# A change to a kernel

A Trainium2 kernel in Tile. Each change is traced through the code before it is run; then its result is given, and at the end why.

## The reference

~~~python
import numpy as np
import jax
import jax.numpy as jnp
def _softmax(x, axis=-1):
    return jax.nn.softmax(x, axis=axis)
def _gelu(x):
    return jax.nn.gelu(x, approximate=True)
def _silu(x):
    return jax.nn.silu(x)
def _sigmoid(x):
    return jax.nn.sigmoid(x)
def _layernorm(x, axis=-1, eps=1e-05):
    m = jnp.mean(x, axis=axis, keepdims=True)
    v = jnp.var(x, axis=axis, keepdims=True)
    return (x - m) / jnp.sqrt(v + eps)
def _scatter_add(tgt, idx, src, axis=0):
    return tgt.at[idx].add(src)
def _segment_sum(src, seg, n):
    return jax.ops.segment_sum(src, seg, n)
kernel_name = 'mk_xattn_ffn_d1_seqx_r4_0defcc'
def setup_inputs(seed: int=0):
    np.random.seed(seed)
    _w = jnp.asarray
    def _rec_inputs():
        import jax
        import jax.numpy as jnp
        _rk = jax.random.key(seed)
        x = 7.22e-05 + 1 * jax.random.normal(jax.random.fold_in(_rk, 1), (64, 128, 256), jnp.float32)
        _lenS = 128 - jax.random.randint(jax.random.fold_in(_rk, 7), (64,), 0, max(1, 128 // 4) + 1, jnp.int32)
        _lenS2 = 128 - jax.random.randint(jax.random.fold_in(_rk, 8), (64,), 0, max(1, 128 // 4) + 1, jnp.int32)
        _ctx_768P = jax.random.normal(jax.random.fold_in(_rk, 11), (64, 16, 192), jnp.float32)
        _ctx_768c = jax.random.dirichlet(jax.random.fold_in(_rk, 511), 0.3 * jnp.ones((16,), jnp.float32), (64, 128))
        _ctx_768t = jnp.einsum('bsk,bkd->bsd', _ctx_768c, _ctx_768P)
        _ctx_768t = _ctx_768t * jax.lax.rsqrt(jnp.mean(jnp.square(_ctx_768t)) + 1e-12) * 0.953939
        ctx_768 = -0.000191848 + 0.999787 * (_ctx_768t + 0.3 * jax.random.normal(jax.random.fold_in(_rk, 611), (64, 128, 192), jnp.float32))
        return (x, ctx_768)
    x, ctx_768 = _rec_inputs()
    def _L0_xattn_setup():
        import jax, jax.numpy as jnp
        import numpy as np
        HEADS = 16
        DIM_HEAD = 64
        QUERY_DIM = 256
        CONTEXT_DIM = 192
        INNER = HEADS * DIM_HEAD
        SCALE = DIM_HEAD ** (-0.5)
        key = jax.random.key(seed)
        ks = jax.random.split(key, 7)
        B, Sq, Skv = (4, 512, 512)
        x = jax.random.normal(ks[0], (B, Sq, QUERY_DIM), dtype=jnp.float32)
        context = jax.random.normal(ks[1], (B, Skv, CONTEXT_DIM), dtype=jnp.float32)
        w_q = jax.random.normal(ks[2], (QUERY_DIM, INNER), dtype=jnp.float32) / np.sqrt(QUERY_DIM)
        w_k = jax.random.normal(ks[3], (CONTEXT_DIM, INNER), dtype=jnp.float32) / np.sqrt(CONTEXT_DIM)
        w_v = jax.random.normal(ks[4], (CONTEXT_DIM, INNER), dtype=jnp.float32) / np.sqrt(CONTEXT_DIM)
        w_o = jax.random.normal(ks[5], (INNER, QUERY_DIM), dtype=jnp.float32) / np.sqrt(INNER)
        b_o = jax.random.normal(ks[6], (QUERY_DIM,), dtype=jnp.float32) * 0.02
        return {'x': x, 'context': context, 'w_q': w_q, 'w_k': w_k, 'w_v': w_v, 'w_o': w_o, 'b_o': b_o}
    _L0_xattn_all = _L0_xattn_setup()
    _L0_xattn_in = {k: v for k, v in _L0_xattn_all.items() if k in ('w_q', 'w_k', 'w_v', 'w_o', 'b_o')}
    del _L0_xattn_all
    def _L0_ffn_setup():
        import jax, jax.numpy as jnp
        import numpy as np
        B, T, D, H, E = (4, 512, 256, 512, 8)
        TOP_K = int(E * 0.25)
        key = jax.random.key(seed)
        ks = jax.random.split(key, 6)
        x = jax.random.normal(ks[0], (B, T, D), dtype=jnp.float32)
        gate = jax.random.normal(ks[1], (D, E), dtype=jnp.float32)
        W1 = jax.random.normal(ks[2], (E, D, H), dtype=jnp.float32) * D ** (-0.5)
        b1 = jnp.zeros((E, H), dtype=jnp.float32)
        W2 = jax.random.normal(ks[3], (E, H, D), dtype=jnp.float32) * H ** (-0.5)
        b2 = jnp.zeros((E, D), dtype=jnp.float32)
        return {'x': x, 'gate': gate, 'W1': W1, 'b1': b1, 'W2': W2, 'b2': b2}
    _L0_ffn_all = _L0_ffn_setup()
    _L0_ffn_in = {k: v for k, v in _L0_ffn_all.items() if k in ('gate', 'W1', 'b1', 'W2', 'b2')}
    del _L0_ffn_all
    return {'x': x, 'ctx_768': ctx_768, 'L0_xattn_w_q': _L0_xattn_in['w_q'], 'L0_xattn_w_k': _L0_xattn_in['w_k'], 'L0_xattn_w_v': _L0_xattn_in['w_v'], 'L0_xattn_w_o': _L0_xattn_in['w_o'], 'L0_xattn_b_o': _L0_xattn_in['b_o'], 'L0_ffn_gate': _L0_ffn_in['gate'], 'L0_ffn_W1': _L0_ffn_in['W1'], 'L0_ffn_b1': _L0_ffn_in['b1'], 'L0_ffn_W2': _L0_ffn_in['W2'], 'L0_ffn_b2': _L0_ffn_in['b2']}
def reference(x, ctx_768, L0_xattn_w_q, L0_xattn_w_k, L0_xattn_w_v, L0_xattn_w_o, L0_xattn_b_o, L0_ffn_gate, L0_ffn_W1, L0_ffn_b1, L0_ffn_W2, L0_ffn_b2):
    import jax
    import jax.numpy as jnp
    def _L0_xattn_ref(x, context, w_q, w_k, w_v, w_o, b_o):
        import jax, jax.numpy as jnp
        import numpy as np
        HEADS = 16
        DIM_HEAD = 64
        QUERY_DIM = 256
        CONTEXT_DIM = 192
        INNER = HEADS * DIM_HEAD
        SCALE = DIM_HEAD ** (-0.5)
        B, Sq, _ = x.shape
        Skv = context.shape[1]
        q = (x @ w_q).reshape(B, Sq, HEADS, DIM_HEAD).transpose(0, 2, 1, 3)
        k = (context @ w_k).reshape(B, Skv, HEADS, DIM_HEAD).transpose(0, 2, 1, 3)
        v = (context @ w_v).reshape(B, Skv, HEADS, DIM_HEAD).transpose(0, 2, 1, 3)
        sim = jnp.einsum('bhid,bhjd->bhij', q, k) * SCALE
        attn = jax.nn.softmax(sim, axis=-1)
        out = jnp.einsum('bhij,bhjd->bhid', attn, v)
        out = out.transpose(0, 2, 1, 3).reshape(B, Sq, INNER)
        return out @ w_o + b_o
    def _L0_ffn_ref(x, gate, W1, b1, W2, b2):
        import jax, jax.numpy as jnp
        import numpy as np
        B, T, D, H, E = (4, 512, 256, 512, 8)
        TOP_K = int(E * 0.25)
        raw_gate = jax.nn.softmax(jnp.einsum('btd,de->bte', x, gate), axis=-1)
        topk_scores, topk_idx = jax.lax.top_k(raw_gate, TOP_K)
        mask = jax.nn.one_hot(topk_idx, E, dtype=raw_gate.dtype).sum(axis=-2)
        gate_topk = mask * raw_gate
        gate_topk = gate_topk / jnp.maximum(gate_topk.sum(axis=-1, keepdims=True), 1e-12)
        h = jax.nn.relu(jnp.einsum('btd,edh->beth', x, W1) + b1[None, :, None, :])
        expert_out = jnp.einsum('beth,ehd->betd', h, W2) + b2[None, :, None, :]
        out = jnp.einsum('bte,betd->btd', gate_topk, expert_out)
        return out
    x = x + _L0_xattn_ref(_layernorm(x, axis=-1), ctx_768, L0_xattn_w_q, L0_xattn_w_k, L0_xattn_w_v, L0_xattn_w_o, L0_xattn_b_o)
    x = x + _L0_ffn_ref(_layernorm(x, axis=-1), L0_ffn_gate, L0_ffn_W1, L0_ffn_b1, L0_ffn_W2, L0_ffn_b2)
    return x
_drawn_inputs = setup_inputs
def setup_inputs(seed=0):
    import zlib
    import numpy as np
    out = dict(_drawn_inputs(seed))
    spreads = {'L0_ffn_b1': (0.0, 0.1), 'L0_ffn_b2': (0.0, 0.1)}
    factors = {}
    for name, (base, spread) in spreads.items():
        noise = np.random.default_rng([zlib.crc32(name.encode()), seed]).standard_normal(out[name].shape)
        drawn = base * np.exp(spread * noise) if base else spread * noise
        out[name] = jnp.asarray(drawn.astype(out[name].dtype))
    for name, factor in factors.items():
        out[name] = (out[name] * factor).astype(out[name].dtype)
    return out
~~~

## The kernel

This version passes the check below.

~~~python
from contextlib import ExitStack
import concourse.bass as bass
import concourse.tile as tile
from concourse import mybir
from concourse.bass import ts
from concourse.masks import make_identity
from concourse._compat import with_exitstack
F32 = mybir.dt.float32
FR = mybir.dt.float32r
BF = mybir.dt.bfloat16
I32 = mybir.dt.int32
AF = mybir.ActivationFunctionType
ALU = mybir.AluOpType
AX = mybir.AxisListType
PSUM = bass.MemoryType.PSUM
TB = 384
class Side:
    PAUSE = "pause"
    def __init__(self, pieces):
        self.pieces, self.stage, self.waits, self.done = pieces, None, False, False
    def step(self):
        got = next(self.pieces, None)
        self.waits = got == self.PAUSE
        if got is None:
            self.done = True
        elif isinstance(got, str) and not self.waits:
            self.stage = got
        return got
    def spare(self):
        if self.done or self.stage is not None or self.waits:
            return 0
        got = self.step()
        return got if isinstance(got, float) else 0
    def finish(self):
        while not self.done and self.stage is None:
            self.step()
    def run(self, stage):
        self.finish()
        assert self.stage == stage, (self.stage, stage)
        self.stage = None
        self.step()
@with_exitstack
def xattn_moe_kernel(
    ctx: ExitStack,
    tc: tile.TileContext,
    x: bass.AP,
    context: bass.AP,
    w_q: bass.AP,
    w_k: bass.AP,
    w_v: bass.AP,
    w_o: bass.AP,
    b_o: bass.AP,
    gate: bass.AP,
    W1: bass.AP,
    b1: bass.AP,
    W2: bass.AP,
    b2: bass.AP,
    out: bass.AP,
):
    nc = tc.nc
    P = 128
    B, S, D = x.shape
    C = context.shape[2]
    INNER = w_q.shape[1]
    DH = 64
    E, _, H = W1.shape
    G = 4
    NG = B // G
    T = G * S
    ND = D // P
    CB = C - P
    NI = INNER // P
    NH = H // P
    SCALE = DH ** -0.5
    EPS = 1e-5
    NTOK = B * S
    AHEAD = T + TB
    REG = NTOK - T + AHEAD
    NB = (2 * NTOK + E * (TB - 1)) // TB
    NBU = 2 * NTOK // TB + E // 2
    NBA = 7
    NT = TB // P
    assert NB % 2 == NBU % 2 and AHEAD % P == 0
    RW = D + E + 1
    TOK = D + E
    keep = ctx.enter_context(tc.tile_pool(name="keep", bufs=1))
    slots = nc.dram_tensor("slots", (E * REG + TB, RW), F32, kind="Internal").ap()
    ident = keep.tile([P, P], F32, name="ident")
    make_identity(nc, ident)
    b1T = keep.tile([P, NH, E], F32, name="b1T")
    free = keep.tile([P, E], F32, name="free")
    for e in range(E):
        nc.gpsimd.memset(free[:, e : e + 1], float(e * REG))
    empty = keep.tile([P, NT, RW], F32, name="empty")
    nc.gpsimd.memset(empty, 0.0)
    def empties():
        emptyi = keep.tile([P, NT], I32, name="emptyi")
        nc.gpsimd.iota(emptyi, pattern=[[P, NT]], base=NTOK, channel_multiplier=1)
        nc.vector.tensor_copy(empty[:, :, TOK], emptyi)
        nc.sync.dma_start(out=slots[E * REG :].rearrange("(i p) d -> p i d", p=P), in_=empty)
        nc.sync.dma_start(out=out[NTOK:].rearrange("(i p) d -> p i d", p=P), in_=empty[:, :, 0:D])
    small = ctx.enter_context(tc.tile_pool(name="small", bufs=2))
    rows = ctx.enter_context(tc.tile_pool(name="rows", bufs=1))
    order = keep.tile([P, G, E], F32, name="order")
    for e in range(E):
        nc.gpsimd.memset(order[:, :, e : e + 1], float(E - e))
    ones = keep.tile([P, P], BF, name="ones")
    nc.vector.memset(ones, 1.0)
    tri = keep.tile([P, P], BF, name="tri")
    nc.gpsimd.affine_select(
        out=tri, in_=ones, pattern=[[1, P]], compare_op=ALU.is_gt, fill=0.0, base=0, channel_multiplier=-1
    )
    toki = rows.tile([P, NG * G], I32, tag="nT", name="toki")
    nc.gpsimd.iota(toki, pattern=[[P, NG * G]], base=0, channel_multiplier=1)
    tok = keep.tile([P, NG * G], F32, name="tok")
    nc.vector.tensor_copy(tok, toki)
    half = keep.tile([P, G], F32, name="half")
    nc.gpsimd.memset(half, -0.5)
    QP = P // 4
    wg = keep.tile([P, ND, QP], F32, name="wg")
    nc.gpsimd.memset(wg, 0.0)
    def layernorm(xs, dst, name):
        mv = small.tile([P, G, 2], F32, tag="mv", name=f"mv_{name}")
        st = small.tile([P, G, 6], F32, tag="st", name=f"st_{name}")
        for t in range(G):
            nc.vector.bn_stats(st[:, t], xs[:, t, :])
            yield 0.35
        for t in range(G):
            nc.vector.bn_aggr(mv[:, t, :], st[:, t])
        yield 0.4
        rs = small.tile([P, G], F32, tag="rs", name=f"rs_{name}")
        nc.vector.tensor_scalar(rs, mv[:, :, 1], EPS, None, ALU.add)
        nc.gpsimd.tensor_tensor(rs, rs, half, ALU.pow)
        yield Side.PAUSE
        for t in range(G):
            nc.vector.tensor_scalar(
                dst[:, t, 0:D], xs[:, t, :], mv[:, t, 0:1], rs[:, t : t + 1], ALU.subtract, ALU.mult
            )
            yield 0.35
    def flat(p):
        return p.rearrange("p t s -> p (t s)")
    scaled = []
    def best(g, n, score, hot):
        m = small.tile([P, G], F32, tag="m", name=f"m{n}_{g}")
        nc.vector.tensor_reduce(m, score, AX.X, ALU.max)
        yield 0.23
        key = small.tile([P, G, E], F32, tag="key", name=f"key{n}_{g}")
        nc.vector.tensor_tensor(key, score, m.unsqueeze(2).to_broadcast([P, G, E]), ALU.is_equal)
        yield 0.23
        nc.vector.tensor_tensor(key, key, order, ALU.mult)
        yield 0.23
        km = small.tile([P, G], F32, tag="km", name=f"km{n}_{g}")
        nc.vector.tensor_reduce(km, key, AX.X, ALU.max)
        yield 0.23
        nc.vector.tensor_tensor(hot, key, km.unsqueeze(2).to_broadcast([P, G, E]), ALU.is_equal)
        yield 0.23
    def dispatch(g, xs):
        yield "out"
        nc.scalar.dma_start(
            out=out[g * T : (g + 1) * T].rearrange("(t p) d -> p t d", p=P), in_=xs
        )
        row = rows.tile([P, G, RW], F32, tag="row", name=f"row_{g}")
        yield from layernorm(xs, row, f"f{g}")
        nc.vector.tensor_copy(row[:, :, TOK], tok[:, ts(g, G)])
        yield "normalised"
        nT = rows.tile([P, ND, T], F32, tag="nT", name=f"nT_{g}")
        for c in range(ND):
            pt = ps_tr.tile([P, G, P], F32, tag="tr", name=f"np_{g}_{c}")
            for t in range(G):
                nc.tensor.transpose(pt[:, t, :], row[:, t, ts(c, P)], ident)
            (nc.scalar.copy if c == 0 else nc.vector.tensor_copy)(nT[:, c], flat(pt))
        yield "logits"
        pl = ps_mm.tile([P, T // 2], F32, tag="mm", name=f"pl_{g}")
        for h in range(2):
            for c in range(ND):
                nc.tensor.matmul(
                    pl[ts(2 * h + c, QP)], wg[:, c], nT[:, c, ts(h, T // 2)], start=True, stop=True
                )
        lg = nT[:, 0, 0 : T // 2]
        nc.scalar.copy(lg, pl)
        yield "turned"
        pg = ps_mm.tile([P, 2, P], F32, tag="mm", name=f"pg_{g}")
        for k in range(2):
            nc.tensor.transpose(pg[:, k], lg[:, ts(k, P)], ident)
        yield Side.PAUSE
        raw = small.tile([P, G, E], F32, tag="praw", name=f"praw_{g}")
        pgv = pg.rearrange("p k (h c e) -> p h k e c", h=2, c=ND)
        for h in range(2):
            nc.vector.tensor_reduce(raw[:, ts(h, 2)], pgv[:, h, :, 0:E], AX.X, ALU.add)
        yield 0.23
        m = small.tile([P, G], F32, tag="gm", name=f"gm_{g}")
        nc.vector.tensor_reduce(m, raw, AX.X, ALU.max)
        yield 0.23
        nc.vector.tensor_tensor(raw, raw, m.unsqueeze(2).to_broadcast([P, G, E]), ALU.subtract)
        yield "exp"
        nc.scalar.activation(raw, raw, AF.Exp)
        yield Side.PAUSE
        s = small.tile([P, G], F32, tag="gs", name=f"gs_{g}")
        nc.vector.tensor_reduce(s, raw, AX.X, ALU.add)
        yield 0.23
        nc.vector.reciprocal(s, s)
        yield 0.23
        nc.vector.tensor_tensor(raw, raw, s.unsqueeze(2).to_broadcast([P, G, E]), ALU.mult)
        yield 0.23
        hot1 = small.tile([P, G, E], F32, tag="hot1", name=f"hot1_{g}")
        yield from best(g, 1, raw, hot1)
        rest = small.tile([P, G, E], F32, tag="rest", name=f"rest_{g}")
        nc.vector.scalar_tensor_tensor(rest, hot1, -2.0, raw, ALU.mult, ALU.add)
        yield 0.23
        hot2 = small.tile([P, G, E], F32, tag="hot2", name=f"hot2_{g}")
        yield from best(g, 2, rest, hot2)
        both = small.tile([P, G + 1, E], BF, tag="both", name=f"both_{g}")
        nc.gpsimd.memset(both[:, G], 0.0)
        nc.vector.tensor_tensor(both[:, 0:G], hot1, hot2, ALU.add)
        yield "places"
        pr = ps_mm.tile([P, G + 1, E], F32, tag="mm", name=f"pr_{g}")
        nc.tensor.matmul(pr, tri, both, start=True, stop=False)
        for t in range(1, G + 1):
            last = t == G
            nc.tensor.matmul(pr[:, t:, :], ones, both[:, : G + 1 - t, :], start=False, stop=last)
        yield Side.PAUSE
        slot = small.tile([P, G, E], F32, tag="slot", name=f"slot_{g}")
        nc.vector.tensor_tensor(
            slot, pr[:, 0:G, :], free.unsqueeze(1).to_broadcast([P, G, E]), ALU.add
        )
        nc.vector.tensor_tensor(free, pr[:, G, :], free, ALU.add)
        yield 0.3
        sel = small.tile([P, 2, G], F32, tag="sel", name=f"sel_{g}")
        nc.vector.tensor_tensor(raw, raw, both[:, 0:G], ALU.mult)
        nc.vector.tensor_tensor(hot1, hot1, slot, ALU.mult)
        yield 0.23
        nc.vector.tensor_reduce(s, raw, AX.X, ALU.add)
        nc.vector.tensor_reduce(sel[:, 0], hot1, AX.X, ALU.add)
        yield 0.23
        nc.vector.tensor_scalar(s, s, 1e-12, None, ALU.max)
        nc.vector.tensor_tensor(hot2, hot2, slot, ALU.mult)
        yield 0.23
        nc.vector.reciprocal(s, s)
        nc.vector.tensor_reduce(sel[:, 1], hot2, AX.X, ALU.add)
        yield 0.23
        nc.vector.tensor_tensor(
            row[:, :, D : D + E], raw, s.unsqueeze(2).to_broadcast([P, G, E]), ALU.mult
        )
        idx = small.tile([P, 2, G], I32, tag="idx", name=f"idx_{g}")
        nc.vector.tensor_copy(idx, sel)
        for k in range(2 * G):
            if k % 3 == 0 or g == NG - 1:
                yield "scatter"
            t, n = divmod(k, 2)
            with tc.issue_after(scaled[-1]):
                d = nc.gpsimd.indirect_dma_start(
                    out=slots,
                    out_offset=bass.IndirectOffsetOnAxis(ap=idx[:, n, t : t + 1], axis=0),
                    in_=row[:, t, :],
                    in_offset=None,
                )
            tc.add_to_no_dep_group("dispatch", d.ins)
            tc.declare_no_dep(d.ins, group="dispatch", reason="each token and choice has its own slot")
            if g >= NG - 2:
                tc.add_to_no_dep_group("last", d.ins)
            if g == NG - 2:
                tc.declare_no_dep(d.ins, group="fill", reason="the empty slots are behind this group's")
    ps_mm = ctx.enter_context(tc.tile_pool(name="ps_mm", bufs=4, space=PSUM))
    ps_tr = ctx.enter_context(tc.tile_pool(name="ps_tr", bufs=2, space=PSUM))
    NK = -(-NTOK // TB)
    def numbered(meta, pattern, base, name):
        i = meta.tile([P] + [n for _, n in pattern], I32, tag="numbers", name=f"{name}i")
        nc.gpsimd.iota(i, pattern=pattern, base=base, channel_multiplier=0)
        f = meta.tile([P] + [n for _, n in pattern], F32, name=name)
        nc.vector.tensor_copy(f, i)
        return f
    def schedule(meta, n, count, begin, name):
        blk = numbered(meta, [[1, n], [0, E + 1]], 0, f"blk{name}")
        cum = meta.tile([P, E + 1], F32, name=f"cum{name}")
        nc.vector.memset(cum[:, 0:1], 0.0)
        nc.vector.tensor_copy(cum[:, 1:], count)
        yield 0.3
        for e in range(1, E):
            nc.vector.tensor_tensor(cum[:, e + 1 : e + 2], cum[:, e + 1 : e + 2], cum[:, e : e + 1], ALU.add)
            yield 0.2
        ge = meta.tile([P, n, E + 1], F32, name=f"ge{name}")
        nc.vector.tensor_tensor(ge, blk, cum.unsqueeze(1).to_broadcast([P, n, E + 1]), ALU.is_ge)
        yield 0.3
        hot = meta.tile([P, n, E], F32, name=f"hot{name}")
        nc.vector.tensor_tensor(hot, ge[:, :, 0:E], ge[:, :, 1:], ALU.subtract)
        shift = meta.tile([P, E], F32, name=f"shift{name}")
        nc.vector.scalar_tensor_tensor(shift, cum[:, 0:E], -float(TB), begin, ALU.mult, ALU.add)
        yield 0.3
        first = meta.tile([P, n, E], F32, name=f"first{name}")
        nc.vector.scalar_tensor_tensor(
            first, blk[:, :, 0:E], float(TB), shift.unsqueeze(1).to_broadcast([P, n, E]), ALU.mult, ALU.add
        )
        yield 0.3
        nc.vector.tensor_tensor(first, first, hot, ALU.mult)
        yield 0.3
        nos = meta.tile([P, 2, n], F32, name=f"nos{name}")
        nc.vector.tensor_reduce(nos[:, 0, :], first, AX.X, ALU.add)
        nc.vector.tensor_reduce(nos[:, 1, :], ge[:, :, 1:E], AX.X, ALU.add)
        yield 0.3
        nc.vector.scalar_tensor_tensor(
            nos[:, 0, :], ge[:, :, E], float(E * REG), nos[:, 0, :], ALU.mult, ALU.add
        )
        nosi = meta.tile([P, 2, n], I32, name=f"nosi{name}")
        nc.vector.tensor_copy(nosi, nos)
        plan[name] = hot, nosi
    def multiples(meta, base, op, name):
        lim = numbered(meta, [[REG, E], [TB, NK]], base, f"lim{name}")
        nc.vector.tensor_tensor(lim, lim, free.unsqueeze(2).to_broadcast([P, E, NK]), op)
        count = meta.tile([P, E], F32, name=f"count{name}")
        nc.vector.tensor_reduce(count, lim, AX.X, ALU.add)
        return count
    def full():
        plan["start"] = numbered(keep, [[REG, E]], 0, "start")
        yield Side.PAUSE
        count = multiples(keep, TB, ALU.is_le, "A")
        yield Side.PAUSE
        yield from schedule(keep, NBA, count, plan["start"], "A")
    plan = {}
    def prefill():
        freei = keep.tile([P, E], I32, name="freei")
        nc.vector.tensor_copy(freei, free)
        for e in range(E):
            r = nc.sync.value_load(freei[0:1, e : e + 1], min_val=e * REG, max_val=e * REG + NTOK - T)
            to = slots[bass.ds(r, AHEAD), :].rearrange("(i p) d -> p i d", p=P)
            for i in range(0, AHEAD // P, NT):
                n = min(NT, AHEAD // P - i)
                d = nc.sync.dma_start(out=to[:, i : i + n], in_=empty[:, 0:n])
                tc.add_to_no_dep_group("fill", d.ins)
                tc.declare_no_dep(d.ins, group="fill", reason="each expert has its own region, and each part its slots")
    def rest(meta):
        done = meta.tile([P, E], F32, name="done")
        nc.vector.tensor_reduce(done, plan["A"][0].rearrange("p n e -> p e n"), AX.X, ALU.add)
        count = multiples(meta, 0, ALU.is_lt, "B")
        total = meta.tile([P, 1], F32, name="total")
        nc.vector.tensor_reduce(total, count, AX.X, ALU.add)
        plan["used"] = meta.tile([P, 1], I32, name="used")
        nc.vector.tensor_copy(plan["used"], total)
        nc.vector.tensor_tensor(count, count, done, ALU.subtract)
        begin = meta.tile([P, E], F32, name="begin")
        nc.vector.scalar_tensor_tensor(begin, done, float(TB), plan["start"], ALU.mult, ALU.add)
        for _ in schedule(meta, NB - NBA, count, begin, "B"):
            pass
    def of(b, what):
        hot, nosi = plan["A" if b < NBA else "B"]
        return (hot if what == "hot" else nosi), (b if b < NBA else b - NBA)
    behind = []
    def numbers(b):
        nosi, k = of(b, "nosi")
        r = nc.sync.value_load(nosi[0:1, 0, k : k + 1], min_val=0, max_val=E * REG)
        e = nc.sync.value_load(nosi[0:1, 1, k : k + 1], min_val=0, max_val=E - 1)
        return r, e
    def fetch(b):
        with tc.issue_after(behind[-1]) if behind else ExitStack():
            r, e = numbers(b)
        w1 = wpool.tile([P, ND, H], F32, tag="w1", name=f"w1_{b}")
        nc.sync.dma_start(
            out=w1,
            in_=W1[bass.ds(e, 1)].rearrange("o (c p) h -> p (o c) h", p=P),
        )
        xb = bpool.tile([P, NT, RW], F32, tag="xb", name=f"xb_{b}")
        d = nc.sync.dma_start(out=xb, in_=slots[bass.ds(r, TB), :].rearrange("(p i) d -> p i d", i=NT))
        if b < NBA:
            tc.declare_no_dep(d.ins, group="last", reason="full blocks end before the last groups' slots")
            tc.declare_no_dep(d.ins, group="fill", reason="full blocks end before the empty slots")
        behind.append(d.ins)
        return xb, w1, e
    def fetch_second(b, e):
        w2 = wpool.tile([P, NH, D], F32, tag="w2", name=f"w2_{b}")
        nc.sync.dma_start(
            out=w2,
            in_=W2[bass.ds(e, 1)].rearrange("o (c p) d -> p (o c) d", p=P),
        )
        bb = wpool.tile([P, D], F32, tag="bb", name=f"bb_{b}", bufs=3)
        nc.sync.dma_start(out=bb, in_=b2[bass.ds(e, 1)].rearrange("o d -> (o d)").partition_broadcast(P))
        return w2, bb
    def split(hi, lo, src):
        nc.scalar.copy(hi, src)
        nc.vector.tensor_tensor(lo, src, hi.bitcast(F32), ALU.subtract)
    def prepare_first(b, xb, w1):
        x_hi = bpool.tile([P, ND, TB], FR, tag="x_hi", name=f"bx_hi_{b}")
        x_lo = bpool.tile([P, ND, TB], FR, tag="x_lo", name=f"bx_lo_{b}")
        w_hi = wpool.tile([P, ND, H], FR, tag="w1_hi", name=f"w1_hi_{b}")
        w_lo = wpool.tile([P, ND, H], FR, tag="w1_lo", name=f"w1_lo_{b}")
        bias = bpool.tile([P, NH], F32, tag="bias", name=f"bias_{b}")
        gt = bpool.tile([P, NT], F32, tag="gt", bufs=4, name=f"gt_{b}")
        tk = bpool.tile([P, NT], I32, tag="tk", bufs=4, name=f"tk_{b}")
        def parts():
            for c in range(ND):
                pt = ps_tr.tile([P, TB], F32, tag="tr", name=f"bxp_{b}_{c}")
                for t in range(NT):
                    nc.tensor.transpose(pt[:, ts(t, P)], xb[:, t, ts(c, P)], ident)
                split(x_hi[:, c], x_lo[:, c], pt)
                split(w_hi[:, c], w_lo[:, c], w1[:, c])
                if c == 0:
                    hot, k = of(b, "hot")
                    bs = bpool.tile([P, NH, E], F32, tag="bs", name=f"bs_{b}")
                    nc.vector.tensor_tensor(
                        bs, b1T, hot[:, k].unsqueeze(1).to_broadcast([P, NH, E]), ALU.mult
                    )
                    nc.vector.tensor_reduce(bias, bs, AX.X, ALU.add)
                if c == 1:
                    hot, k = of(b, "hot")
                    gs = bpool.tile([P, NT, E], F32, tag="gs", name=f"gs_{b}")
                    nc.vector.tensor_tensor(
                        gs, xb[:, :, D : D + E], hot[:, k].unsqueeze(1).to_broadcast([P, NT, E]), ALU.mult
                    )
                    nc.vector.tensor_reduce(gt, gs, AX.X, ALU.add)
                    nc.vector.tensor_copy(tk, xb[:, :, TOK])
                yield
        return (x_hi, x_lo, w_hi, w_lo, bias), (gt, tk), parts()
    def prepare_second(b, w2):
        w_hi = wpool.tile([P, NH, D], FR, tag="w2_hi", name=f"w2_hi_{b}")
        w_lo = wpool.tile([P, NH, D], FR, tag="w2_lo", name=f"w2_lo_{b}")
        def parts():
            for c in range(ND):
                half = ts(c, NH // ND)
                split(w_hi[:, half], w_lo[:, half], w2[:, half])
                yield
        return (w_hi, w_lo), parts()
    def first_layer(b, n, x_hi, x_lo, w_hi, w_lo, bias):
        ph = ps_mm.tile([P, TB], F32, tag="mm", name=f"ph_{b}_{n}")
        for c in range(ND):
            terms = [(w_hi, x_hi), (w_hi, x_lo), (w_lo, x_hi)]
            for k, (w, a) in enumerate(terms):
                nc.tensor.matmul(
                    ph, w[:, c, ts(n, P)], a[:, c], start=(c + k == 0), stop=(c == ND - 1 and k == 2)
                )
        h = hp.tile([P, TB], F32, tag="h", name=f"h_{b}_{n}")
        nc.scalar.activation(h, ph, AF.Relu, bias=bias[:, n : n + 1])
        h_hi = hp.tile([P, TB], FR, tag=f"h_hi{n}", name=f"h_hi_{b}_{n}")
        nc.scalar.activation(h_hi, ph, AF.Relu, bias=bias[:, n : n + 1])
        h_lo = hp.tile([P, TB], FR, tag=f"h_lo{n}", name=f"h_lo_{b}_{n}")
        nc.vector.tensor_tensor(h_lo, h, h_hi.bitcast(F32), ALU.subtract)
        return h_hi, h_lo
    def second_layer(b, t, hs, bb, w_hi, w_lo, gt, tk):
        y = bpool.tile([P, D], F32, tag="y", name=f"y_{b}_{t}", bufs=3)
        pool, tag = (ps_y, "y") if t < 2 else (ps_mm, "mm")
        py = pool.tile([P, D], F32, tag=tag, name=f"py_{b}_{t}")
        for n in range(NH):
            h_hi, h_lo = hs[n]
            terms = [(h_hi, w_hi), (h_hi, w_lo), (h_lo, w_hi)]
            for k, (a, w) in enumerate(terms):
                nc.tensor.matmul(
                    py, a[:, ts(t, P)], w[:, n], start=(n + k == 0), stop=(n == NH - 1 and k == 2)
                )
        nc.vector.tensor_tensor(y, py, bb, ALU.add)
        nc.gpsimd.tensor_tensor(y, y, gt[:, t : t + 1].to_broadcast([P, D]), ALU.mult)
        d = nc.gpsimd.indirect_dma_start(
            out=out,
            out_offset=bass.IndirectOffsetOnAxis(ap=tk[:, t : t + 1], axis=0),
            in_=y,
            in_offset=None,
            compute_op=ALU.add,
        )
        tc.add_to_no_dep_group(f"combine{b}", d.ins)
        tc.declare_no_dep(d.ins, group=f"combine{b}", reason="an expert has a token once")
    def experts(begin, end):
        behind.clear()
        got = {b: fetch(b) for b in range(begin, begin + 2)}
        w2, bb = fetch_second(begin, got[begin][2])
        first, gated, parts = prepare_first(begin, *got[begin][:2])
        yield
        for _ in parts:
            yield
        pend = None
        for b in range(begin, end):
            got.pop(b)
            if b + 2 < end:
                got[b + 2] = fetch(b + 2)
            second, parts2 = prepare_second(b, w2)
            if b + 1 < end:
                following, gated2, parts = prepare_first(b + 1, *got[b + 1][:2])
            hs = []
            for n in range(NH):
                hs.append(first_layer(b, n, *first))
                next(parts if n < ND else parts2, None)
                if pend is not None and n > 0:
                    second_layer(pend[0], n - 1, *pend[1:])
                yield
            pend = (b, hs, bb) + second + gated
            if b + 1 < end:
                w2, bb = fetch_second(b + 1, got[b + 1][2])
            first, gated = following, gated2
        for t in range(NT):
            second_layer(pend[0], t, *pend[1:])
    with ExitStack() as ctx1:
        const = ctx1.enter_context(tc.tile_pool(name="const", bufs=1))
        xpool = ctx1.enter_context(tc.tile_pool(name="xpool", bufs=2))
        one = ctx1.enter_context(tc.tile_pool(name="one", bufs=1))
        two = ctx1.enter_context(tc.tile_pool(name="two", bufs=2))
        early = ctx1.enter_context(ExitStack())
        inputs = early.enter_context(tc.tile_pool(name="inputs", bufs=1, side="right"))
        inputs2 = early.enter_context(tc.tile_pool(name="inputs2", bufs=2, side="right"))
        ps_sc = early.enter_context(tc.tile_pool(name="ps_sc", bufs=1, space=PSUM))
        AB = 2
        def load_x(g):
            xs = xpool.tile([P, G, D], F32, tag="x", name=f"x_{g}")
            nc.sync.dma_start(out=xs, in_=x[g * G : (g + 1) * G].rearrange("b p d -> p b d"))
            return xs
        def load_context(g):
            cs = inputs.tile([P, G, 2 * P], F32, tag="ctx", name=f"ctx_{g}")
            src = context[g * G : (g + 1) * G].rearrange("b p d -> p b d")
            nc.sync.dma_start(out=cs[:, :, 0:C], in_=src)
            nc.sync.dma_start(out=cs[:, :, C : C + CB], in_=src[:, :, P:C])
            return cs
        def halves(dst_hi, dst_lo, src, scale=1.0):
            nc.scalar.mul(dst_hi, src, scale)
            nc.vector.scalar_tensor_tensor(dst_lo, src, scale, dst_hi.bitcast(F32), ALU.mult, ALU.subtract)
        def weights(n, parts, scale=1.0):
            hi = inputs.tile([P, 2, INNER], FR, name=f"w{n}_hi")
            lo = inputs.tile([P, 2, INNER], FR, name=f"w{n}_lo")
            def columns():
                for k in range(2):
                    cols = ts(k, INNER // 2)
                    raw = two.tile([P, 2, INNER // 2], F32, tag="at", bufs=AB, name=f"w{n}_{k}")
                    for r, c, src in parts:
                        nc.sync.dma_start(out=raw[r, c], in_=src[:, cols])
                    yield
                    halves(hi[:, :, cols], lo[:, :, cols], raw, scale)
                    yield
            return (hi, lo), columns()
        def query_weights():
            return weights("q", [(slice(0, P), c, w_q[ts(c, P)]) for c in range(ND)], SCALE)
        def context_weights(n, w):
            lower, upper = slice(0, CB), slice(CB, P)
            return weights(n, [(slice(0, P), 0, w[0:P]), (lower, 1, w[P:C]), (upper, 1, w[P:C])])
        def output_weights():
            hi = const.tile([P, NI, D], FR, name="wo_hi")
            lo = const.tile([P, NI, D], FR, name="wo_lo")
            wov = w_o.rearrange("(c p) n -> p c n", p=P)
            for c in range(2):
                raw = two.tile([P, NI // 2, D], F32, tag="at", bufs=AB, name=f"wo_{c}")
                nc.sync.dma_start(out=raw, in_=wov[:, ts(c, NI // 2)])
                halves(hi[:, ts(c, NI // 2)], lo[:, ts(c, NI // 2)], raw)
            return hi, lo
        def first_bias():
            b1r = const.tile([E * NH, P], F32, name="b1r")
            nc.sync.dma_start(out=b1r, in_=b1.rearrange("e (c p) -> (e c) p", p=P))
            b1p = ps_mm.tile([P, E, NH], F32, tag="mm", name="b1p")
            nc.tensor.transpose(b1p.rearrange("p e n -> p (e n)"), b1r, ident[: E * NH, : E * NH])
            nc.vector.tensor_copy(b1T, b1p.rearrange("p e n -> p n e"))
        turned = []
        def context_side(g):
            cs = cin.pop(g)
            pt = ps_tr.tile([P, G, P], F32, tag="tr", name=f"cap_{g}")
            for t in range(G):
                nc.tensor.transpose(pt[:, t, :], cs[:, t, 0:P], ident)
            a_hi = inputs2.tile([P, T], FR, tag="ca_hi", name=f"ca_hi_{g}")
            nc.scalar.copy(a_hi, flat(pt))
            a_lo = inputs2.tile([P, T], FR, tag="ca_lo", name=f"ca_lo_{g}")
            nc.vector.tensor_tensor(a_lo, flat(pt), a_hi.bitcast(F32), ALU.subtract)
            pt = ps_tr.tile([P, G, P], F32, tag="tr", name=f"cbp_{g}")
            for t in range(G):
                nc.tensor.transpose(pt[:, t, :], cs[:, t, P : 2 * P], ident)
            b = inputs2.tile([P, T], FR, tag="cb", name=f"cb_{g}")
            turned.append(nc.scalar.copy(b, flat(pt)).ins)
            nc.vector.tensor_tensor(b[CB:P], flat(pt)[CB:P], b.bitcast(F32)[CB:P], ALU.subtract)
            return a_hi, a_lo, b
        def normalised(g):
            xn = inputs.tile([P, G, D], F32, tag="xn", name=f"xn_{g}")
            return xn, Side(layernorm(xin[g], xn, f"a{g}"))
        def add_bias(g):
            with tc.issue_after(scaled[-1]):
                nc.gpsimd.tensor_tensor(xin[g], xin[g], bo.unsqueeze(1).to_broadcast([P, G, D]), ALU.add)
        def query_side(g, xn):
            hi = inputs.tile([P, ND, T], FR, tag="x_hi", name=f"x_hi_{g}")
            lo = inputs.tile([P, ND, T], FR, tag="x_lo", name=f"x_lo_{g}")
            def parts():
                for c in range(ND):
                    pt = ps_tr.tile([P, G, P], F32, tag="tr", name=f"xp_{g}_{c}")
                    for t in range(G):
                        nc.tensor.transpose(pt[:, t, :], xn[:, t, ts(c, P)], ident)
                    turned.append(nc.scalar.copy(hi[:, c], flat(pt)).ins)
                    nc.vector.tensor_tensor(lo[:, c], flat(pt), hi[:, c].bitcast(F32), ALU.subtract)
                    yield
            return (hi, lo), parts()
        def context_terms(c, w, cols_c, cols_w):
            a_hi, a_lo, b = c
            hi, lo = w
            return [
                (a_hi[:, cols_c], hi[:, 0, cols_w]),
                (a_lo[:, cols_c], hi[:, 0, cols_w]),
                (a_hi[:, cols_c], lo[:, 0, cols_w]),
                (b[:, cols_c], hi[:, 1, cols_w]),
                (b[0:CB, cols_c], lo[0:CB, 1, cols_w]),
            ]
        def values(g, n, t, c):
            u = n * G + t
            v = one.tile([P, 512], F32, tag=f"v{n}{t}", name=f"v_{g}_{n}_{t}")
            pv = ps_mm.tile([P, 512], F32, tag="mm", name=f"pv_{g}_{u}")
            terms = context_terms(c, wv, ts(t, P), ts(n, 512))
            for k, (a, w) in enumerate(terms):
                nc.tensor.matmul(pv, a, w, start=(k == 0), stop=(k == len(terms) - 1))
            if t%2==1:
                nc.vector.tensor_copy(v, pv)
            else:
                nc.scalar.copy(v, pv)
            vs[n, t] = v
        def project_queries(g, i, xT):
            hi, lo = xT
            pq = ps_mm.tile([P, T], F32, tag="mm", name=f"pq_{g}_{i}")
            terms = []
            for k in range(ND):
                terms += [
                    (wq_hi[:, k, ts(i, P)], hi[:, k]),
                    (wq_hi[:, k, ts(i, P)], lo[:, k]),
                    (wq_lo[:, k, ts(i, P)], hi[:, k]),
                ]
            for k, (w, a) in enumerate(terms):
                nc.tensor.matmul(pq, w, a, start=(k == 0), stop=(k == len(terms) - 1))
            q = inputs2.tile([P, 2, T], FR, tag="q", bufs=QB, name=f"q_{g}_{i}")
            nc.scalar.copy(q[:, 0], pq)
            nc.vector.tensor_tensor(q[:, 1], pq, q.bitcast(F32)[:, 0], ALU.subtract)
            qs = []
            for h in range(2):
                qs.append(inputs2.tile([P, T], FR, tag=f"qs{h}", bufs=SB, name=f"qs_{g}_{i}_{h}"))
                for u in range(2):
                    nc.sync.dma_start(out=qs[h].bitcast(F32)[ts(u, DH)], in_=q.bitcast(F32)[ts(h, DH), u])
            return qs
        def project_keys(g, i, c):
            pk = ps_mm.tile([P, T], F32, tag="mm", name=f"pk_{g}_{i}")
            terms = context_terms(c, wk, slice(0, T), ts(i, P))
            for k, (a, w) in enumerate(terms):
                nc.tensor.matmul(pk, w, a, start=(k == 0), stop=(k == len(terms) - 1))
            pkt = pk.rearrange("p (t k) -> p t k", k=S)
            k = inputs2.tile([P, G, 2, S], FR, tag="k", bufs=QB, name=f"k_{g}_{i}")
            nc.scalar.copy(k[:, :, 0], pkt)
            nc.vector.tensor_tensor(k[:, :, 1], pkt, k.bitcast(F32)[:, :, 0], ALU.subtract)
            ks = []
            for h in range(2):
                ks.append(inputs2.tile([P, G, 2, S], FR, tag=f"ks{h}", bufs=SB + 1, name=f"ks_{g}_{i}_{h}"))
                for u in range(2):
                    nc.sync.dma_start(out=ks[h].bitcast(F32)[ts(u, DH)], in_=k.bitcast(F32)[ts(h, DH)])
            return ks
        def scores(g, i, h, qs, ks):
            if h == 0:
                at[g * NI + i] = two.tile([P, 2, G, S], F32, tag="at", bufs=AB, name=f"at_{g}_{i}")
                sums[g * NI + i] = small.tile([P, 2, G], F32, tag="sm", name=f"sm_{g}_{i}")
            a = at[g * NI + i][:, h]
            sc = ps_sc.tile([P, G, 2, S], F32, tag="sc", name=f"sc_{g}_{i}_{h}")
            for t in range(G):
                nc.tensor.matmul(
                    sc[:, t].rearrange("p u k -> p (u k)"),
                    qs[h][:, ts(t, P)],
                    ks[h][:, t].rearrange("p u k -> p (u k)"),
                    start=True,
                    stop=True,
                )
            nc.scalar.copy(a, sc[:, :, 1])
            mx = small.tile([P, G], F32, tag="mx", name=f"mx_{g}_{i}_{h}")
            nc.vector.tensor_tensor(a, sc[:, :, 0], a, ALU.add)
            nc.vector.tensor_reduce(mx, a, AX.X, ALU.max, negate=True)
            return mx
        def weights_of(g, i, h, mx):
            a, sm = at[g * NI + i], sums[g * NI + i]
            for t in range(G):
                nc.scalar.activation(
                    a[:, h, t], a[:, h, t], AF.Exp, bias=mx[:, t : t + 1], accum_out=sm[:, h, t : t + 1]
                )
        def scale(g, i, h):
            a, sm = at[g * NI + i], sums[g * NI + i]
            rc = small.tile([P, G], F32, tag="rc", name=f"rc_{g}_{i}_{h}")
            nc.vector.reciprocal(rc, sm[:, h])
            d = nc.gpsimd.tensor_tensor(a[:, h], a[:, h], rc.unsqueeze(2).to_broadcast([P, G, S]), ALU.mult)
            scaled.append(d.ins)
        def turn(g, i, at):
            aT = []
            for h in range(2):
                pt = ps_tr.tile([P, G, S], F32, tag="tr", name=f"atp_{g}_{i}_{h}")
                for t in range(G):
                    nc.tensor.transpose(pt[:, t, :], at[:, h, t], ident)
                a = two.tile([P, G, S], F32, tag="aT", name=f"aT_{g}_{i}_{h}")
                turned.append(nc.scalar.copy(a, pt).ins)
                aT.append(a)
            return aT
        def mix(g, i, aT):
            col = i * P % 512
            po = ps_mm.tile([P, T], F32, tag="mm", name=f"av_{g}_{i}")
            for t in range(G):
                for h in range(2):
                    nc.tensor.matmul(
                        po[ts(h, DH), ts(t, P)],
                        vs[i * P // 512, t][:, col + h * DH : col + (h + 1) * DH],
                        aT[h][:, t, :],
                        start=True,
                        stop=True,
                    )
            hi = one.tile([P, T], FR, tag=f"o_hi{i % NO}", name=f"o_hi_{g}_{i}")
            nc.scalar.copy(hi, po)
            lo = one.tile([P, T], FR, tag=f"o_lo{i % NO}", name=f"o_lo_{g}_{i}")
            nc.vector.tensor_tensor(lo, po, hi.bitcast(F32), ALU.subtract)
            return hi, lo
        outputs = {}
        NO = 2
        def project(g, t, oT):
            po, first = outputs.get((g, t), (None, 0))
            for i in range(first, len(oT)):
                if i % NO == 0:
                    po = ps_mm.tile([P, D], F32, tag="mm", name=f"po_{g}_{t}_{i}")
                hi, lo = oT[i]
                terms = [(hi, wo_hi), (hi, wo_lo), (lo, wo_hi)]
                for k, (a, w) in enumerate(terms):
                    nc.tensor.matmul(
                        po, a[:, ts(t, P)], w[:, i], start=(i % NO + k == 0), stop=(i % NO == NO - 1 and k == 2)
                    )
                if i % NO == NO - 1:
                    nc.vector.tensor_tensor(xin[g][:, t, :], po, xin[g][:, t, :], ALU.add)
            outputs[g, t] = po, len(oT)
        NJ = NG * NI
        cT, xT, vs, qk, keys, at, sums = {}, {}, {}, {}, {}, {}, {}
        QB, SB = 2, 2
        wk, wk_parts = context_weights("k", w_k)
        wv, wv_parts = context_weights("v", w_v)
        (wq_hi, wq_lo), wq_parts = query_weights()
        with tc.manual_schedule():
            cin = {0: load_context(0)}
            next(wk_parts)
            next(wv_parts)
            xin = {0: load_x(0)}
            next(wq_parts)
            cT[0] = context_side(0)
            next(wk_parts)
            next(wv_parts)
            xn, norm = normalised(0)
            norm.finish()
            ks = [project_keys(0, i, cT[0]) for i in range(2)]
            next(wq_parts)
            for t in range(G):
                values(0, 0, t, cT[0])
            xT[0], parts = query_side(0, xn)
            for _ in parts:
                pass
            for i in range(2):
                qk[i] = project_queries(0, i, xT[0]), ks[i]
            bo = const.tile([P, D], F32, name="bo")
            nc.sync.dma_start(out=bo, in_=b_o.partition_broadcast(P))
        for parts in (wk_parts, wq_parts, wv_parts):
            for _ in parts:
                pass
        for i in range(2):
            qs, ks = qk.pop(i)
            for h in range(2):
                weights_of(0, i, h, scores(0, i, h, qs, ks))
                if (i, h) != (1, 0):
                    scale(0, i, h)
        add_bias(0)
        qk[2] = project_queries(0, 2, xT[0]), project_keys(0, 2, cT[0])
        keys[3] = project_keys(0, 3, cT[0])
        wo_hi, wo_lo = output_weights()
        first_bias()
        cin[1] = load_context(1)
        nc.sync.dma_start(out=wg[:, :, 0:E], in_=gate.rearrange("(c p) e -> p c e", p=P))
        empties()
        oT = []
        routing = norm = Side(iter(()))
        def spare(time):
            while time > 0:
                left = time
                for side in (routing, norm):
                    time -= side.spare()
                if time == left:
                    break
            for side in (routing, norm):
                side.waits = False
        ctx2 = ExitStack()
        ctx2.enter_context(tc.manual_schedule(engines={mybir.EngineType.PE, mybir.EngineType.Activation, mybir.EngineType.DVE}))
        for j in range(NJ):
            if j == NJ:
                ctx2.close()
            g, i = divmod(j, NI)
            g2 = (j - 1) // NI
            more = g + 1 < NG
            route = routing.run if j >= NI else lambda stage: None
            spare([1.5,1.5][i % 2])
            if j + 1 < NJ:
                scale(*divmod(j + 1, NI), 0)
            if j + 3 < NJ:
                g3, i3 = divmod(j + 3, NI)
                qk[j + 3] = project_queries(g3, i3, xT[g3]), keys.pop(j + 3)
            if j + 4 < NJ:
                g3, i3 = divmod(j + 4, NI)
                keys[j + 4] = project_keys(g3, i3, cT[g3])
            if i == 4:
                route("exp")
            if i == 7:
                route("scatter")
            if i % NO == 0 and j > 0:
                for t in range(2):
                    project(g2, t, oT)
            spare([0.4,0][i % 2])
            aT = turn(g, i, at.pop(j))
            if j + 2 < NJ:
                qs, ks = qk.pop(j + 2)
                mx = scores(*divmod(j + 2, NI), 0, qs, ks)
            if i == 4 and more:
                norm.finish()
                xT[g + 1], parts = query_side(g + 1, xn)
                for _ in parts:
                    pass
            if 0 < j < NJ - 1:
                weights_of(*divmod(j + 1, NI), 1, mxb)
            if i % NO == 0 and j > 0:
                for t in range(2, G):
                    project(g2, t, oT)
                if i == 0:
                    routing = Side(dispatch(g2, xin.pop(g2)))
                    routing.finish()
                    oT = []
            if i == 2:
                route("normalised")
            spare([1.0,1.0][i % 2])
            if 0 < j < NJ - 1:
                scale(*divmod(j + 1, NI), 1)
            if i < G:
                values(g, 1, i, cT[g])
            elif more:
                values(g + 1, 0, i - G, cT[g + 1])
            if g == 0 and i == 2:
                cT[1] = context_side(1)
            if i == 6 and g + 2 < NG:
                cT[g + 2] = context_side(g + 2)
            oT.append(mix(g, i, aT))
            if i == 2:
                route("logits")
            if i == 3:
                route("turned")
            if i == 5:
                route("places")
            spare([0.6, 0.6][i % 2])
            if j + 2 < NJ:
                mxb = scores(*divmod(j + 2, NI), 1, qs, ks)
                weights_of(*divmod(j + 2, NI), 0, mx)
            if i == 0 and j > 0:
                routing.run("out")
            if i > 5:
                route("scatter")
            if more:
                if i == 1:
                    xin[g + 1] = load_x(g + 1)
                elif i == 2:
                    xn, norm = normalised(g + 1)
                elif i == 4:
                    add_bias(g + 1)
                    if g + 2 < NG:
                        cin[g + 2] = load_context(g + 2)
            if not more and i == 1:
                norm = Side(full())
            if not more and i == 6:
                routing.finish()
                prefill()
            if not more and i == 5:
                norm.finish()
                early.close()
                wpool = ctx.enter_context(tc.tile_pool(name="wpool", bufs=2, side="right"))
                bpool = ctx.enter_context(tc.tile_pool(name="bpool", bufs=2, side="right"))
                hp = ctx.enter_context(tc.tile_pool(name="hp", bufs=2, side="right"))
                ps_y = ctx.enter_context(tc.tile_pool(name="ps_y", bufs=2, space=PSUM))
                work = experts(0, NBU)
                next(work)
            if not more and i > 5:
                next(work)
                next(work)
        if NJ >= NJ:
            ctx2.close()
        for t in range(G):
            project(NG - 1, t, oT)
        routing = Side(dispatch(NG - 1, xin.pop(NG - 1)))
        routing.run("out")
        routing.finish()
    meta = ctx.enter_context(tc.tile_pool(name="meta", bufs=1))
    for n, _ in enumerate(work):
        if routing.stage and n not in (4,):
            routing.run(routing.stage)
            routing.finish()
        if n == 8:
            rest(meta)
    used = nc.values_load(plan["used"][0:1, 0:1], min_val=0, max_val=NB)
    for b in range(NBU, NB, 2):
        with tc.If(used > b):
            for _ in experts(b, min(b + 2, NB)):
                pass
_INS = [
    "x", "ctx_768", "L0_xattn_w_q", "L0_xattn_w_k", "L0_xattn_w_v", "L0_xattn_w_o", "L0_xattn_b_o",
    "L0_ffn_gate", "L0_ffn_W1", "L0_ffn_b1", "L0_ffn_W2", "L0_ffn_b2",
]
def kernel(**inputs):
    import numpy as _np
    import concourse.bacc as _bacc
    import concourse.tile as _tile
    from concourse import mybir as _mybir
    from concourse.bass_utils import run_bass_kernel_spmd as _run
    nc = _bacc.Bacc("TRN2", target_bir_lowering=False, num_devices=1)
    arrays, args = {}, []
    for name in _INS:
        a = _np.ascontiguousarray(inputs[name])
        arrays[f"in_{name}_dram"] = a
        args.append(nc.dram_tensor(f"in_{name}_dram", a.shape, _mybir.dt.from_np(a.dtype), kind="ExternalInput").ap())
    b, s, d = inputs["x"].shape
    args.append(nc.dram_tensor("out_dram", (b * s + TB, d), _mybir.dt.float32, kind="ExternalOutput").ap())
    with _tile.TileContext(nc) as tc:
        xattn_moe_kernel(tc, *args)
    r = _run(nc, [arrays], core_ids=[0])
    return r.results[0]["out_dram"][: b * s].reshape(b, s, d)
~~~

## The check

Each version is built for the chip and then run in the instruction-level simulator with its race detector on. The run must end, and the outputs must be finite and agree with the reference within bounds. A version can fail by a data race, a semaphore race, a deadlock, NaN or inf, wrong values, a read of memory that it has not written, or a refusal by the build. The simulator fills memory that was never written with NaN and refuses most reads of bytes that still belong to an earlier tile. Tile gives a tile its slot at its first write; tiles of one tag take their slots in the order in which the code first writes them, while other ready work may be reordered; a deadlock over slots is found when the kernel is built. The race detector takes semaphore waits and drains, with what follows from them, as order. Queue order serves between TensorE's matmuls and transposes, except in the row-tile case below; on another engine it does not order a compute instruction's write after an earlier compute instruction's read, whatever the distance. It also counts as data races, when nothing orders them, two engines on one PSUM bank and 32-partition quadrant, reads included; two matmuls from different row tiles of one tiling mode into one bank and quadrant; and two Pool instructions in which different Q7 cores both read or both write the same 16 partitions, the cores being counted from each operand's start partition. A wait on an engine's compute instruction covers its earlier compute instructions. Most reads of SBUF or PSUM bytes last written under another tensor's name are refused, padding included.

## Change 1, to the kernel above

~~~diff
--- before.py
+++ after.py
@@ -327,6 +327,7 @@
                 d = nc.sync.dma_start(out=to[:, i : i + n], in_=empty[:, 0:n])
                 tc.add_to_no_dep_group("fill", d.ins)
                 tc.declare_no_dep(d.ins, group="fill", reason="each expert has its own region, and each part its slots")
+            yield
     def rest(meta):
         done = meta.tile([P, E], F32, name="done")
         nc.vector.tensor_reduce(done, plan["A"][0].rearrange("p n e -> p e n"), AX.X, ALU.add)
@@ -847,7 +848,8 @@
                 norm = Side(full())
             if not more and i == 6:
                 routing.finish()
-                prefill()
+                fills = prefill()
+                next(fills)
             if not more and i == 5:
                 norm.finish()
                 early.close()
@@ -869,6 +871,8 @@
         routing.finish()
     meta = ctx.enter_context(tc.tile_pool(name="meta", bufs=1))
     for n, _ in enumerate(work):
+        if n % 2 == 0:
+            next(fills, None)
         if routing.stage and n not in (4,):
             routing.run(routing.stage)
             routing.finish()
~~~

### Trace

1. Hunks.
- `prefill` gains a `yield` after each expert's fills, so it becomes a generator. It touches `freei`, `free`, `empty` and DRAM `slots`.
- At the last group's `i == 6`, `prefill()` becomes `fills = prefill(); next(fills)`.
- In the final loop over `work`, `next(fills, None)` runs at even `n`, ahead of the routing stage in the same trip.
- No tile, tag, PSUM bank or shape changes.

2. Sizes. B=64 and S=128 give NTOK=8192, with T=512, NG=16, TB=384. AHEAD=896 and REG=8192-512+896=8576. NBU=42+4=46, so `work` has far more than 14 trips. The generator body needs 8 resumptions: e=0 at `i == 6`, then e=1..7 at n=0,2,4,6,8,10,12. All experts do get filled, and n=14 exhausts the generator harmlessly.

3. Does `freei` keep the right numbers across the pauses? `nc.vector.tensor_copy(freei, free)` runs on the first `next`, after group 14's "places" (`i == 5`) updated `free` and before group 15's. It is a `keep` tile with one writer. Later `value_load`s of `freei[0:1, e : e + 1]` see the old starts even after `free` moves. So r for expert e is the first slot that group 15 will use there. The bound `e*REG+NTOK-T` holds, and 896 rows from r stay within the region. That closes the address question.

4. What do the fills have to precede? Group 15 scatters real rows to slots starting at each r, at most 512 of them per expert. Each fill covers r..r+895, so it contains all of them. Every fill of an expert must therefore land before group 15's rows for that expert.

5. Group 15's stages. After `routing.run("out"); routing.finish()` the stage is "normalised". Each permitted trip runs one stage:
- n=0 normalised, n=1 logits, n=2 turned, n=3 exp.
- n=4 is skipped by `n not in (4,)`.
- n=5 places, which ends at the first "scatter", since `g == NG - 1` yields before each k.
- n=6 issues scatter k=0, n=7 k=1, n=8 k=2, and so on to n=13 with k=7.

6. The two sequences merged:
- n=0: fill e1. n=2: fill e2. n=4: fill e3.
- n=6: fill e4, then scatter k=0.
- n=7: scatter k=1.
- n=8: fill e5, then k=2. n=9: k=3.
- n=10: fill e6, then k=4. n=11: k=5.
- n=12: fill e7, then k=6. n=13: k=7.

Experts 0..4 are filled in time. Expert 5 is filled after k=0,1 (t=0, both choices), expert 6 after k=0..3, and expert 7 after k=0..5.

7. Does a dependency undo this? Fills declare freedom only from group "fill". Group 15's scatters join "dispatch" and "last" and declare freedom only from "dispatch". `if g == NG - 2` restricts the freedom from "fill" to group 14. Tile therefore orders the pairs as traced: scatter k=0, then fill e5. The waits exist, so this is an ordered overwrite and not a race, but in the wrong direction.

8. Consequence. About 256/8=32 assignments of expert 5, 512/8=64 of expert 6 and 768/8=96 of expert 7 are replaced by `empty` rows: zero activations, zero gates and token number at or above NTOK. Those tokens' indices vanish from the blocks, so their expert term is never added to `out`. Roughly 190 assignments lose their gated expert output. Everything stays finite, since the empty rows are written zeros and scatter only into the TB spare rows.

9. Do the readers get there earlier, or fail another way? In the final loop, block 0 finishes at n=0,1, block 1 takes n=2..5, block 2 n=6..9, block 3 n=10..13 and block 4 n=14..17. The fetch of block 7, the first from plan B, comes at n=18, after every fill and scatter. Fetches of blocks below 7 read full blocks only, disjoint from the fills. `rest(meta)` at n=8 reads `free` after "places" at n=5. No unwritten slot is read.

10. Deadlock? A fill on the SP queue waits for Pool scatters traced earlier, and those wait for nothing on SP that is traced later. `issue_after(scaled[-1])` names an old Pool instruction. No cycle appears. Group 14's remaining scatters at `i == 7` precede fills e1..e7 in the trace, and their slots lie before r, so the bytes are disjoint.

11. Weighing. The overwrite of expert 5..7 slots follows from trace order with waits behind it, so it holds on every schedule. No race, hang or build refusal shows ahead of it. The forecast is finite but wrong output for part of the last 512 tokens.

Verdict before the run: it gives wrong values (chance of passing: 3 in 100).

### Result

The version gave wrong values.

~~~text
output 0 (64, 128, 256): relative error 4.944e-02 (under 2e-2 is asked for); farthest at (60, 53, 205): -1.460307240486145 for -4.5127787590026855
~~~

## Trying a fix

Step 6 found it: the fills of experts 5 to 7 are traced after group 15's first scatters. The farthest element, (60, 53, 205), is token 7733, in group 15's `t` 0, scattered at `n` 6 and 7. The repair must trace all eight fills before `k` 0's scatter.

~~~diff
--- before.py
+++ after.py
@@ -872,6 +872,5 @@
     meta = ctx.enter_context(tc.tile_pool(name="meta", bufs=1))
     for n, _ in enumerate(work):
-        if n % 2 == 0:
-            next(fills, None)
+        next(fills, None)
         if routing.stage and n not in (4,):
             routing.run(routing.stage)
~~~

Experts 1 to 7 are now filled at `n` 0 to 6, and expert 7's fill stands ahead of the routing stage that issues scatter `k` 0 at `n` 6. Every scatter of group 15 then waits for all fills and overwrites their empty rows. The count has no trip to spare. `freei` still holds the old starts, no tile is added, and the fills wait for nothing traced later, so a race or deadlock is unlikely. Chance of passing: 93 in 100.

The patched version passed the check.

The run confirms that one fill per trip removes the wrong values; the patched version was not run on a chip. This cures the fault, since each piece is traced before the scatters whose rows it covers. The fills stay spread over trips, but the spacing of two trips is given up, and with it any interleaving of fills with group 15's scatters. The run does not say which expert's rows the farthest element had lost.

## Why change 1 failed

The rule is that an `empty` row must be traced before the real row for the same slot. It comes from the 896 rows that each fill writes from `r`, the expert's `free` value before group 15, where group 15 puts its real rows. The passing kernel was protected by running all of `prefill()` at `i == 6`, before group 15 was dispatched. By the code, a chip would lose the same rows, because the waits enforce the wrong order there too (not run).

The trace in hindsight. The forecast of wrong values was right. Step 6 decided it by merging the two sequences, and step 7 showed that the pairs are ordered and do not race. The average is 32 + 64 + 96 = 192 assignments, for "Roughly 190"; it assumes even routing, so it is an estimate. The failing run settles that the values stay finite and that the damage reaches group 15. It reports neither a race nor a hang, as steps 7 and 10 expected. The patched version's pass agrees with both steps.

To carry over. When a bulk initialisation is split into pieces interleaved with the writers of the same memory, list both sequences by trip and check that each piece is traced before the first real write it covers. Automatic dependencies keep whatever order the code states, even when it is the wrong one.
